# A change to a kernel

A Trainium2 kernel in raw Bass. Each change is traced through the code before it is run; then its result is given, and at the end why.

## The inputs

The reference program's inputs, by name, type and shape:

~~~text
x: float32 [64, 64, 1024]
cond_512: float32 [64, 128]
L0_cond_weights: float32 [4, 64, 64, 3]
L0_cond_biases: float32 [4, 64]
L0_cond_mod_w: float32 [4, 64, 128]
L0_cond_mod_b: float32 [4, 64]
L1_cond_weights: float32 [4, 64, 64, 3]
L1_cond_biases: float32 [4, 64]
L1_cond_mod_w: float32 [4, 64, 128]
L1_cond_mod_b: float32 [4, 64]
L2_cond_weights: float32 [4, 64, 64, 3]
L2_cond_biases: float32 [4, 64]
L2_cond_mod_w: float32 [4, 64, 128]
L2_cond_mod_b: float32 [4, 64]
L3_cond_weights: float32 [4, 64, 64, 3]
L3_cond_biases: float32 [4, 64]
L3_cond_mod_w: float32 [4, 64, 128]
L3_cond_mod_b: float32 [4, 64]
~~~

## The kernel

This version passes the check below. Parts that the changes do not touch are left out, as marked.

~~~python
from contextlib import ExitStack
import numpy as np
import concourse.bass as bass
from concourse import mybir
F32 = mybir.dt.float32
F32R = mybir.dt.float32r
ALU = mybir.AluOpType
ACT = mybir.ActivationFunctionType
IDENT = ACT.Identity
NB, C, L, SD = 64, 64, 1024, 128
NBLK, NLAY, K = 4, 4, 3
NL = NBLK * NLAY
SCALE = 1.0 / float(np.sqrt(C * K ** 2))
EPS = 1e-8
M = L // 2
XW = M + 1
ZPAD = 2
GS = 8
NG = NB // GS
NR = 3
QS = 4
STEPS = [(2 * (p // (2 * NBLK)) + p % 2, (p // 2) % NBLK) for p in range(NG * NBLK)]
NS = len(STEPS)
NN = NS * GS
NQ = NN // QS
# ... lines 26 to 33 stand in the diff
def blur_table():
    t = np.zeros((2 * C, NJ * K), np.float32)
    for half in range(2):
        for j in range(NJ):
            for c in range(K):
                i = 2 * j - 8 - half + 4 + c
                if -6 <= 2 * j - 8 - half <= 2 and 0 <= i < 7:
                    t[half * C:(half + 1) * C, j * K + c] = ALLBLUR[i] / 32.0
    return t
def build(nc, x, style, weights, biases, mod_w, mod_b, ident_d, coef_d, out):
    ctx = ExitStack()
    with ctx:
        def sb(name, shape, dt=F32):
            return ctx.enter_context(nc.sbuf_tensor(name, shape, dt))
# ... lines 48 to 64 stand in the diff
        xh = [sb(f"xh{i}", [128, XW + 1], F32R) for i in range(2)]
# ... lines 66 to 81 stand in the diff
        b1 = sb("b1", [C, GS, 2, 9])
        b2 = sb("b2", [C, GS, 2, 8])
        ye = sb("ye", [C, GS, 2, 8])
        se = sb("se", [C, GS, 2, 8])
        ve = sb("ve", [C, GS, 2, 5])
        oe = sb("oe", [128, GS, 2, 2])
        en = sb("en", [128, 2, GS, 2])
        def xcols(lo, n):
            return X[:, 2 * GS:3 * GS, :].rearrange("p s m -> p (s m)")[:, lo:lo + n]
        LC = NLAY * C
        wnat = xcols(0, NL * C * K)[0:C].rearrange("p (l w) -> p l w", l=NL)
        wsq = xcols(0, LC * K)[C:128].rearrange("p (l t c) -> p l t c", l=NLAY, t=K)
        wsum = wsq[:, :, 0, :]
        ssq = xcols(LC * K, LC)[C:128].rearrange("p (l b) -> p l b", l=NLAY)
        sall, dall, var, tmp = (xcols(NL * C * K + i * LC, LC).rearrange("p (l b) -> p l b", l=NLAY) for i in range(4))
        mwn = ot[0][:, :].rearrange("p (l d) -> p l d", l=NL // 2)
        mwT = ot[0][:, :].rearrange("p (l c) -> p l c", l=NL)
        rf = [ot[1][:, i * NJ * C:(i + 1) * NJ * C].rearrange("p (j c) -> p j c", j=NJ) for i in range(2)]
        ident = ot[1][:, 2 * NJ * C:2 * NJ * C + 128]
# ... lines 101 to 106 stand in the diff
        coef = misc[:, 2 * NB + 2 * NL:2 * NB + 2 * NL + NJ * K]
        bv = xcols(LC * K + LC, 2 * NB)[C:128].rearrange("p (i b) -> p i b", i=2)
        s = {n: sem(f"s_{n}") for n in [
# ... lines 110 to 118 stand in the diff
        s_raw = [sem(f"s_raw{i}") for i in range(2)]
        s_out = [sem(f"s_out{i}") for i in range(2)]
        def where(n):
            st, i = divmod(n, GS)
            g, k = STEPS[st]
            return st, k, g * GS + i, (g % NR) * GS + i
# ... lines 125 to 132 left out
        def v_at(n):
            q, i = divmod(n + V_LEAD, QS)
            return q if i == 0 and 0 <= q < NQ else None
        def g_at(n):
            q, i = divmod(n + G_LEAD, QS)
            return q if i == 0 and 0 <= q < NQ else None
# ... lines 139 to 143 left out
        def setup_at(n):
            if n < -4:
                return 0, (9 + n,)
            k, i = n // (2 * GS) + 1, n % (2 * GS)
            return (k, SETUP_SLOTS.get(i, ())) if 0 <= n and k < NBLK else (None, ())
        FIRST = -V_LEAD
        block = ctx.enter_context(nc.Block())
        def load_weights(engine, k):
            engine.dma_start(mwn[:, 2 * k:2 * k + 2, :],
                             mod_w[k].rearrange("(a l) c d -> (l c) a d", l=2)).then_inc(s_w[k], 16)
            engine.dma_start(wnat[:, 4 * k:4 * k + 4, :], weights[k].rearrange("l o i t -> o l (i t)")).then_inc(s_w[k], 16)
            engine.dma_start(w1nat[:, k, :], weights[k][1].rearrange("o i t -> o (i t)")).then_inc(s_w[k], 16)
        @block.sync
        def _(sp):
            def load(b):
# ... lines 159 to 161 left out
                else:
                    sp.wait_ge(s["z0"], 1)
# ... lines 164 to 173 left out
            for k in range(NBLK):
                sp.dma_start(vecn[4 * k:4 * k + 4, :], mod_b[k]).then_inc(s["c_small"], 16)
                sp.dma_start(vecn[NL + 4 * k:NL + 4 * k + 4, :], biases[k]).then_inc(s["c_small"], 16)
# ... lines 177 to 186 left out
            for i in range(2):
                sp.wait_ge(s_out[i], 16 * (NB // 4))
        @block.tensor
        def _(pe):
            fl = ps[:, EP:EP + 2, :].rearrange("p k n -> p (k n)")
            def twice(at, n, a, b, first=True, last=True):
                for h in range(2):
                    m = pe.matmul(fl[h * C:(h + 1) * C, at:at + n], a, b, start=first, stop=last, skip_group_check=True)
                return m
            def setup(k, stage):
                if stage == 0:
                    pe.wait_ge(s_w[k], 48)
                    if k >= 1:
# ... lines 200 to 209 stand in the diff
                    pe.wait_ge(s["wT"], k + 1)
                    for l in range(NLAY):
                        m = twice(l * NB, NB, mwT[:, 4 * k + l, :], styleT)
                    m.then_inc(s["Sp"], 1)
# ... lines 214 to 225 stand in the diff
                    pe.wait_ge(s["bv2"], k + 1)
# ... lines 227 to 233 stand in the diff
            for h in range(2):
                m = pe.matmul(ps[h * C:(h + 1) * C, 0, NB:NB + 2 * NL], vecn, ident[0:2 * NL, 0:2 * NL],
                              start=True, stop=True, skip_group_check=True)
            m.then_inc(s["tr0"], 1)
            for stage in range(3):
                if stage == 1:
                    pe.wait_ge(s["vec"], 1)
                setup(0, stage)
            pe.wait_ge(s["z0"], 3)
            def products(out_ap, ah, al, bh, bl, first, last):
# ... lines 244 to 249 stand in the diff
                if i == 0:
                    pe.wait_ge(s["w0l"], q + 1)
                if n >= 2:
                    pe.wait_ge(s["zlo"], n - 1)
                for d in range(2):
                    w = slice(d * 128, d * 128 + 128)
                    m = products(ps[:, ZP + b, :], w0h[q % 2][:, i, w], w0l[q % 2][:, i, w],
                                 xh[b][:, d:d + M], xl[b][:, d:d + M], d == 0, d == 1)
                m.then_inc(s["conv0"], 1)
            def convg(n):
                q, i, b = n // QS, n % QS, n % 2
                pe.wait_ge(s["zlo"], n + 1)
                if i % 2 == 0:
                    pe.wait_ge(s["gl"], 2 * q + 1 + i // 2)
                if n >= 2:
# ... lines 265 to 285 stand in the diff
                pe.wait_ge(s["rt"], k + 1)
                seen = set()
                for jw in range(NJ - 1):
                    for sg in range(4):
                        for o in range(3):
                            if 4 * sg - 2 * o - 6 != 2 * jw - 8:
# ... lines 292 to 301 stand in the diff
                k = STEPS[st][1]
                bank = EP + stage % 2
                started = min(NBLK, (st - 1) // 2 + 2)
                if stage < 3:
                    pe.wait_ge(s[("sq", "tabs" if st % 2 == 0 else "var", "bv2")[stage]], started)
                base = ps[0:C, bank, :]
                if stage == 0:
# ... lines 309 to 315 stand in the diff
                    pe.wait_ge(s["ze"], st + 1)
                    even = base[:, 0:GS * 12].rearrange("p (s e t) -> p s e t", s=GS, e=2)
                    odd = base[:, GS * 12:GS * 22].rearrange("p (s e t) -> p s e t", s=GS, e=2)
                    w1 = w1nat[:, k, :].rearrange("p (i t) -> p i t", t=K)
                    pe.matmul(even, w1[:, :, 0], ze[:, :, :, 1:7], start=True, stop=False, skip_group_check=True)
                    pe.matmul(even, w1[:, :, 2], ze[:, :, :, 0:6], start=False, stop=True, skip_group_check=True)
                    pe.matmul(odd, w1[:, :, 1], ze[:, :, :, 1:6], start=False, stop=True,
                              skip_group_check=True).then_inc(s["uE"], 1)
                elif stage == 2:
# ... lines 325 to 331 stand in the diff
                    pe.wait_ge(s["ve"], st + 1)
# ... lines 333 to 339 stand in the diff
                if 0 <= n + 1 < NN:
                    conv0(n + 1)
                k, stages = setup_at(n)
                for stage in stages:
                    if stage in range(5):
                        setup(k, stage)
                if g_at(n) is not None:
                    g_products(g_at(n))
# ... lines 348 to 357 left out
        def _(act):
            load_weights(act, 0)
            fl = ps[:, EP:EP + 2, :].rearrange("p k n -> p (k n)")
            def xcopy(b):
                act.wait_ge(s_raw[b % 2], 32 * (b // 2 + 1))
                if b >= NR * GS:
                    act.wait_ge(s["xnew"], nth(b - NR * GS, NBLK - 1) + 1)
                    act.wait_ge(s["eap"], nth(b - NR * GS, NBLK - 1) // GS)
                sl = (b // GS % NR) * GS + b % GS
                act.activation(X[:, sl, :], raw[b % 2][:, 0:2 * XW:2], ACT.Copy).then_inc(s["xcopy"], 1)
# ... lines 368 to 375 stand in the diff
                    if k == 0:
                        act.wait_ge(s["z0"], 2)
# ... lines 378 to 386 stand in the diff
            for stage in range(3):
                setup(0, stage)
            act.wait_ge(s["z0"], 3)
            def xhi(n):
                st, k, b, sl = where(n)
                if k == 0:
                    act.wait_ge(s["xcopy"], b + 1)
                else:
                    act.wait_ge(s["xnew"], n - 2 * GS + 1)
                    act.wait_ge(s["eap"], st - 1)
                if n >= 2:
                    act.wait_ge(s["conv0"], n - 1)
                act.activation(xh[n % 2][:, 0:XW], X[:, sl, :], IDENT, bias=Bk[:, k, b:b + 1]).then_inc(s["xhi"], 1)
            def zhi(n):
                st, k, b, sl = where(n)
                act.wait_ge(s["conv0"], n + 1)
                if n >= 2:
                    act.wait_ge(s["convg"], n - 1)
                act.activation(zh[n % 2][:, ZPAD:ZPAD + M], ps[:, ZP + n % 2, :], IDENT,
                               bias=tab["bz"][:, k, b:b + 1]).then_inc(s["zhi"], 1)
            def xb(n):
                st, k, b, sl = where(n)
                act.wait_ge(s["xlo"], n + 1)
                act.wait_ge(s["en"], st + 1)
                act.activation(X[:, sl, :], X[:, sl, :], IDENT, bias=Bk[:, NBLK, b:b + 1]).then_inc(s["xb"], 1)
            def w0hi(q):
# ... lines 413 to 428 stand in the diff
                    act.wait_ge(s["G"], q)
# ... lines 430 to 439 stand in the diff
                if 0 <= n + 2 < NN:
                    xhi(n + 2)
                if g_at(n - 2) is not None:
                    ghi(g_at(n - 2))
                if v_at(n - 1) is not None:
                    vhi(v_at(n - 1))
                k, stages = setup_at(n)
                for stage in stages:
                    if stage in (0, 1, 2):
                        setup(k, stage)
                if n >= 0 and where(n)[1] == NBLK - 1:
                    xb(n)
                if n >= 0 and loads_at(n) is not None:
# ... lines 453 to 458 stand in the diff
        def _(dve):
            chain = [0]
            def link(ins):
                chain[0] += 1
                ins.then_inc(s["dve_set"], 1)
                dve.wait_ge(s["dve_set"], chain[0])
            def bc(a, n):
                return a.unsqueeze(2).broadcast_to([a.shape[0], a.shape[1], n])
            fl = ps[:, EP:EP + 2, :].rearrange("p k n -> p (k n)")
            def setup(k, stage):
                T = {n: t[:, k, :] for n, t in tab.items()}
                mb, bi = vec[:, 4 * k:4 * k + 4], [vec[:, NL + 4 * k + l:NL + 4 * k + l + 1] for l in range(NLAY)]
                def ch(a):
# ... lines 472 to 479 stand in the diff
                    dve.wait_ge(s["Sp"], k + 1)
                    link(dve.tensor_tensor(sall, fl[:, 0:4 * NB].rearrange("p (l b) -> p l b", l=NLAY), bc(mb, NB), ALU.add))
                    dve.tensor_tensor(ssq, sall[C:128], sall[C:128], ALU.mult).then_inc(s["sq"], 1)
                elif stage == 2:
                    dve.wait_ge(s["Dp"], k + 1)
                    dve.tensor_scalar(var, fl[:, 512:512 + 4 * NB].rearrange("p (l b) -> p l b", l=NLAY),
                                      SCALE * SCALE, EPS, ALU.mult, ALU.add).then_inc(s["var"], 1)
# ... lines 487 to 494 left out
                elif stage == "tables":
                    dve.scalar_tensor_tensor(tmp[:, 0, :], var[:, 0, :], 1.0 / (SCALE * SCALE), dall[:, 0, :],
                                             ALU.mult, ALU.mult)
                    dve.tensor_copy(T["S0"], sall[:, 0, :])
                    dve.tensor_tensor(T["T1"], dall[:, 0, :], dall[:, 1, :], ALU.mult)
                    dve.tensor_tensor(T["E1"], sall[:, 2, :], sall[:, 1, :], ALU.mult)
                    dve.tensor_tensor(T["E2"], sall[:, 3, :], dall[:, 2, :], ALU.mult)
                    dve.tensor_copy(T["D3"], dall[:, 3, :])
                    dve.tensor_tensor(T["ub"], sall[:, 2, :], ch(bi[1]), ALU.mult)
                    link(dve.tensor_tensor(T["sbb"], sall[:, 3, :], ch(bi[2]), ALU.mult))
                    link(dve.tensor_tensor(T["bz"], tmp[:, 0, :], ch(bi[0]), ALU.mult))
# ... lines 506 to 518 stand in the diff
                    dve.wait_ge(s["bp1"], k + 1)
                    link(dve.tensor_tensor(bv[:, 1, :], fl[C:128, 0:NB], T["E2"][C:128], ALU.mult))
                    dve.tensor_tensor(bv[:, 1, :], bv[:, 1, :], T["sbb"][C:128], ALU.add).then_inc(s["bv2"], 1)
                else:
                    dve.wait_ge(s["bp2"], k + 1)
# ... lines 524 to 538 stand in the diff
                st, k, b, sl = where(n)
                dve.wait_ge(s["xhi"], n + 1)
                dve.scalar_tensor_tensor(xl[n % 2][:, 0:XW], X[:, sl, :], Bk[:, k, b:b + 1],
                                         xh[n % 2][:, 0:XW].bitcast(F32), ALU.add, ALU.subtract).then_inc(s["xlo"], 1)
            def zlo(n):
                st, k, b, sl = where(n)
                dve.wait_ge(s["zhi"], n + 1)
                dve.scalar_tensor_tensor(zl[n % 2][:, ZPAD:ZPAD + M], ps[:, ZP + n % 2, :], tab["bz"][:, k, b:b + 1],
                                         zh[n % 2][:, ZPAD:ZPAD + M].bitcast(F32), ALU.add, ALU.subtract) \
                    .then_inc(s["zlo"], 1)
            def xnew(n):
                st, k, b, sl = where(n)
                dve.wait_ge(s["convg"], n + 1)
                dve.wait_ge(s["en"], st + 1)
                o = ps[:, OP + n % 2, :]
                if k < NBLK - 1:
                    dve.scalar_tensor_tensor(X[:, sl, 1:M], o[:, 1:M], tab["D3"][:, k, b:b + 1], X[:, sl, 1:M],
                                             ALU.mult, ALU.add).then_inc(s["xnew"], 1)
# ... lines 557 to 564 left out
                dve.scalar_tensor_tensor(t[:, 2:L - 2:2], o[C:128, 1:M - 1], tab["D3"][C:128, k, b:b + 1],
                                         X[C:128, sl, 1:M - 1], ALU.mult, ALU.add).then_inc(s["xnew"], 1)
            def vfull(q):
                st, k, b, sl = where(q * QS)
                dve.wait_ge(s["V"], q + 1)
                if q >= 1:
                    dve.wait_ge(s["vl"], q)
                e = tab["E1"][:, k, b:b + QS].unsqueeze(1).unsqueeze(3).broadcast_to([128, 3, QS, C])
                pv = ps[:, VG:VG + 2, :].rearrange("p k (o s c) -> p (k o) s c", s=QS, c=C)[:, 0:3]
# ... lines 574 to 581 stand in the diff
                    dve.wait_ge(s["G"], q + 1)
                    if q >= 1:
                        dve.wait_ge(s["gl"], 2 * q)
                pg = ps[:, VG:VG + 2, :].rearrange("p k (o s c) -> p s (k o) c", s=QS, c=C)
                for row in ((0, 1), (0, 1))[part]:
                    if part == 0:
                        src, dst = pg[0:C], gp[row * C:row * C + C, :, row:8:2, :]
                        t1, ns = tab["T1"][0:C, k, b:b + QS], 4
                    else:
                        src, dst = pg[C:128, :, 1:4], gp[row * C:row * C + C, :, 1 + row:6 + row:2, :]
                        t1, ns = tab["T1"][C:128, k, b:b + QS], 3
                    t1 = t1.unsqueeze(2).unsqueeze(3).broadcast_to([C, QS, ns, C])
# ... lines 594 to 603 stand in the diff
                b = g * GS
                base = ps[0:C, EP + stage % 2, :]
                def t(name, n):
                    return tab[name][0:C, k, b:b + GS].unsqueeze(2).unsqueeze(3).broadcast_to([C, GS, 2, n])
                if stage == 0:
                    dve.wait_ge(s["zE"], st + 1)
                    dve.tensor_tensor(ze[:, :, :, 1:6], base[:, 0:GS * 10].rearrange("p (s e t) -> p s e t", s=GS, e=2),
                                      t("bz", 5), ALU.add).then_inc(s["zv"], 1)
                elif stage == 1:
# ... lines 613 to 615 left out
                    dve.tensor_tensor(ue[:, :, :, 2:12:2], base[:, GS * 12:GS * 22].rearrange("p (s e t) -> p s e t", s=GS, e=2),
                                      t("E1", 5), ALU.mult).then_inc(s["uv"], 1)
                elif stage == 2:
                    dve.wait_ge(s["sE"], st + 1)
                    sv_ = base[:, 0:GS * 12].rearrange("p (s e t) -> p s e t", s=GS, e=2)
                    for e in range(2):
                        ins = dve.scalar_tensor_tensor(se[:, :, e, 2 - 2 * e:8 - 2 * e], sv_[:, :, e, :], 0.25,
                                                       tab["E2"][0:C, k, b:b + GS].unsqueeze(2).broadcast_to([C, GS, 6]),
                                                       ALU.mult, ALU.mult)
                    ins.then_inc(s["sv"], 1)
# ... lines 626 to 632 left out
            for n in range(FIRST, NN):
# ... lines 634 to 639 left out
                if v_at(n - 1) is not None:
                    vlo(v_at(n - 1))
                k, stages = setup_at(n)
                for stage in stages:
                    setup(k, stage)
                st, stage = edge_at(n)
                if st is not None:
# ... lines 647 to 652 stand in the diff
                    if g_at(n - part) is not None:
                        gplace(g_at(n - part), part)
            xnew(NN - 1)
        @block.gpsimd
        def _(pool):
            counts, open_ = {"gl": 2}, {}
            def sig(ins, name="chp", by=1):
                ins.then_inc(s[name], by)
                counts[name] = open_[name] = counts.get(name, 0) + by
            def fence():
                for name, n in open_.items():
                    pool.wait_ge(s[name], n)
                open_.clear()
            def link(ins):
                sig(ins)
                fence()
            for r in raw:
                sig(pool.memset(r[0:C, 0:1], 0.0))
                sig(pool.memset(r[0:C, L + 1:L + 2], 0.0))
                fence()
                link(pool.memset(r[C:128, L:L + 2], 0.0))
            for a in (xe, ze, ue, ye, se):
# ... lines 675 to 699 stand in the diff
                pool.wait_ge(s["w03"], k + 1)
                if q >= 1:
                    pool.wait_ge(s["V"], q)
# ... lines 703 to 718 stand in the diff
                return X[:, (g % NR) * GS:(g % NR + 1) * GS, :]
            def edge_x(st):
                g, k = STEPS[st]
# ... lines 722 to 724 left out
                else:
                    pool.wait_ge(s["xnew"], GS * (st - 1))
                    pool.wait_ge(s["eap"], st - 1)
                if st >= 1:
                    pool.wait_ge(s["zE"], st)
                xv = x_ends(st)
                for e in range(2):
                    lo, hi = (slice(1, 4), slice(0, 3)) if e == 0 else (slice(M - 2, M + 1), slice(M - 3, M))
                    at = 1 - e
# ... lines 734 to 739 left out
                sig(pool.tensor_tensor(xf, xf, tab["S0"][0:C, k, b:b + GS].unsqueeze(2).broadcast_to([C, GS, 14]),
                                   ALU.mult), "xe")
# ... lines 742 to 748 left out
            def blur(dst, src, n, off, last, name):
                a1, a2 = b1[:, :, :, 0:n + 2], b2[:, :, :, 0:n + 1]
                for e in range(2):
                    o = off[e]
                    ins = pool.tensor_tensor(a1[:, :, e, :], src[:, :, e, o:o + n + 2], src[:, :, e, o + 1:o + n + 3], ALU.add)
# ... lines 754 to 756 left out
                for e in range(2):
                    o = last[e]
                    ins = pool.tensor_tensor(dst[:, :, e, o:o + n], b2[:, :, e, 0:n], b2[:, :, e, 1:n + 1], ALU.add)
# ... lines 760 to 768 left out
            def edge_s(st):
# ... lines 770 to 772 left out
                for e in range(2):
                    sv_ = se[:, :, e, 2 - 2 * e:8 - 2 * e]
                    ins = pool.tensor_tensor(sv_, sv_, tab["sbb"][0:C, k, b:b + GS].unsqueeze(2).broadcast_to([C, GS, 6]), ALU.add)
# ... lines 776 to 778 left out
            def edge_o(st):
                g, k = STEPS[st]
                b = g * GS
                xv = x_ends(st)
# ... lines 783 to 788 left out
                ins = pool.tensor_tensor(ev[C:128], oe[C:128, :, :, 0], xv[C:128, :, 0:M:M - 1], ALU.add)
                if k == NBLK - 1:
                    link(ins)
                    ins = pool.tensor_tensor(ev, ev, Bk[:, NBLK, b:b + GS].unsqueeze(2).broadcast_to([128, GS, 2]), ALU.add)
                sig(ins, "en")
                fence()
            def edge_apply(st):
                g, k = STEPS[st]
                b = g * GS
                pool.wait_ge(s["xnew"], GS * (st + 1))
                xv, ev = x_ends(st), en[:, st % 2, :, :]
# ... lines 800 to 808 stand in the diff
            def finish(n):
                st, k, b, sl = where(n)
                pool.wait_ge(s["en"], st + 1)
# ... lines 812 to 815 left out
                ev = en[:, st % 2, b % GS, :]
                fence()
                link(pool.tensor_copy(t[:, 0:L - 1:L - 2], ev[C:128]))
# ... lines 819 to 845 stand in the diff
    import concourse.bacc as bacc
    from concourse.bass_utils import run_bass_kernel_spmd
    nc = bacc.Bacc("TRN2", target_bir_lowering=False, num_devices=1)
# ... lines 849 to 864 left out
~~~

## The check

Each version is built for the chip and then run in the instruction-level simulator with its race detector on. The run must end, and the outputs must be finite and agree with the reference within bounds. A version can fail by a data race, a semaphore race, a deadlock, NaN or inf, wrong values, a read of memory that it has not written, or a refusal by the build. The simulator fills memory that was never written with NaN and refuses most reads of bytes that still belong to an earlier tile.

## Change 1, to the kernel above

~~~diff
--- before.py
+++ after.py
@@ -26,8 +26,9 @@
 V_LEAD, G_LEAD = 6, 4
 EDGE_SLOTS = (3, 4, 6, 7)
 SETUP_SLOTS = {0: (0,), 1: (1,), 2: (2,), 3: ("newton",), 4: ("tables",), 5: (3,), 6: ("R0",), 7: ("R1",), 8: (4,),
-               9: ("R2",), 10: ("R3",)}
+               9: ("R2", "W2"), 10: ("R3",)}
 FIRST_COPIES = {-6: (0, 4), -5: (4, 8), -3: (8, 10), -2: (10, 12), -1: (12, 14), 0: (14, 16)}
+LT = {0: 0, 2: 1, 3: 2}
 NJ = 7
 ALLBLUR = [1, 6, 15, 20, 15, 6, 1]
 ZP, OP, VG, EP = 0, 2, 4, 6
@@ -48,17 +49,19 @@
         def sem(name):
             return ctx.enter_context(nc.semaphore(name))
         ps = ctx.enter_context(nc.psum_tensor("ps", [128, 8, 512], F32))
-        wT = sb("wT", [128, NL, K, C])
+        wT = sb("wT", [128, NBLK, 3, K, C])
         w1nat = sb("w1nat", [C, NBLK, C * K])
         w0f = sb("w0f", [128, NBLK, 4, C])
         w3f = sb("w3f", [128, NBLK, 2, C])
-        w2l = sb("w2l", [128, NBLK, 4, C])
+        w2h = sb("w2h", [128, NBLK, 4, C], F32R)
+        w2l = sb("w2l", [128, NBLK, 4, C], F32R)
+        w2d = sb("w2d", [128, NBLK, 4, C], F32R)
         rh = sb("rh", [128, NBLK, NJ, C], F32R)
         rl = sb("rl", [128, NBLK, NJ, C], F32R)
+        rd = sb("rd", [128, NBLK, NJ - 2, C], F32R)
         names = ["S0", "T1", "bz", "E1", "E2", "D3", "ub", "sbb", "c3"]
         tab = {n: sb(f"t_{n}", [128, NBLK, NB]) for n in names}
         Bk = sb("Bk", [128, NBLK + 1, NB])
-        nBk = sb("nBk", [128, NBLK + 1, NB])
         X = sb("X", [128, NR * GS, XW])
         raw = [sb(f"raw{i}", [128, 2 * XW]) for i in range(2)]
         ot = [sb(f"ot{i}", [128, L]) for i in range(2)]
@@ -66,16 +69,17 @@
         xl = [sb(f"xl{i}", [128, XW + 1], F32R) for i in range(2)]
         zh = [sb(f"zh{i}", [128, M + 4], F32R) for i in range(2)]
         zl = [sb(f"zl{i}", [128, M + 4], F32R) for i in range(2)]
-        w0q = sb("w0q", [128, QS, 4 * C])
         w0h = [sb(f"w0h{i}", [128, QS, 4 * C], F32R) for i in range(2)]
         w0l = [sb(f"w0l{i}", [128, QS, 4 * C], F32R) for i in range(2)]
         w3q = sb("w3q", [128, 2, QS, C])
+        w3h = sb("w3h", [128, 2, QS, C], F32R)
+        w3l = sb("w3l", [128, QS, C], F32R)
         vf = sb("vf", [128, 3, QS, C])
         vh = sb("vh", [128, 3, QS, C], F32R)
-        vl = sb("vl", [128, 3, QS, C], F32R)
+        vl = sb("vl", [128, 2, QS, C], F32R)
         gp = sb("gp", [128, QS, 8, C])
-        gh = [sb(f"gh{i}", [128, QS, 8, C], F32R) for i in range(2)]
-        gl = [sb(f"gl{i}", [128, QS, 8, C], F32R) for i in range(2)]
+        gh = [sb(f"gh{i}", [128, QS // 2, 8, C], F32R) for i in range(3)]
+        gl = [sb(f"gl{i}", [128, QS // 2, 8, C], F32R) for i in range(3)]
         xe = sb("xe", [C, GS, 2, 7])
         ze = sb("ze", [C, GS, 2, 7])
         ue = sb("ue", [C, GS, 2, 13])
@@ -101,6 +105,7 @@
         style_n = ot[1][0:NB, 0:SD]
         vecn = ot[1][0:2 * NL, SD:SD + C]
         misc = sb("misc", [128, 2 * NB + 2 * NL + NJ * K])
+        w1T = sb("w1T", [128, K, C])
         styleT = misc[:, 0:NB]
         beta = misc[:, NB:2 * NB]
         vec = misc[:, 2 * NB:2 * NB + 2 * NL]
@@ -110,9 +115,9 @@
             "c_small",
             "tr0", "vec",
             "tr", "wT", "Sp", "sq", "Dp", "var", "rcp", "sqrt", "bp1", "bv1", "bv2", "bp2", "tabs", "w03",
-            "rt", "wl", "dve_set", "z0",
+            "rt", "w2h", "w2l", "dve_set", "z0",
             "xcopy", "xhi", "xlo", "conv0", "zhi", "zlo", "convg", "xnew",
-            "w3q", "w0q", "w0h", "w0l", "V", "vf", "vh", "vl", "G", "gp", "gh", "gl",
+            "w3q", "w0h", "w3h", "w3l", "w0l", "V", "vf", "vh", "vl", "G", "gp", "gh", "gl",
             "xe", "zE", "zv", "ze", "uE", "uv", "ye", "sE", "sv", "ve", "oE", "ov", "en", "eap",
             "xb", "oed", "chv", "chp", "cha"]}
         s_w = [sem(f"s_w{k}") for k in range(NBLK)]
@@ -200,10 +205,10 @@
                         pe.wait_ge(s["ov"], 2 * k - 1)
                     for j in range(2):
                         pe.transpose(fl[:, j * 128:j * 128 + 128], mwn[:, 2 * k + j, :], ident)
-                    for l in range(NLAY):
+                    for at, l in enumerate((0, 2, 3, 1)):
                         w = wnat[:, 4 * k + l, :].rearrange("p (i t) -> p i t", t=K)
                         for t in range(K):
-                            a = 4 * C + (l * K + t) * C
+                            a = 4 * C + (at * K + t) * C
                             m = twice(a, C, w[:, :, t], ident[0:C, 0:C])
                     m.then_inc(s["tr"], 1)
                 elif stage == 1:
@@ -214,12 +219,12 @@
                 elif stage == 2:
                     pe.wait_ge(s["sq"], k + 1)
                     for l in range(NLAY):
-                        m = twice(512 + l * NB, NB, wsum[:, l, :], ssq[:, l, :])
+                        m = twice(512 + l * NB, NB, wsum[:, 3 if l == 1 else LT[l], :], ssq[:, l, :])
                     m.then_inc(s["Dp"], 1)
                 elif stage == 3:
                     pe.wait_ge(s["bv1"], k + 1)
                     for t in range(K):
-                        m = pe.matmul(fl[C:128, 0:NB], wT[C:128, 4 * k + 2, t, :], bv[:, 0, :],
+                        m = pe.matmul(fl[C:128, 0:NB], wT[C:128, k, LT[2], t, :], bv[:, 0, :],
                                       start=(t == 0), stop=(t == K - 1), skip_group_check=True)
                     m.then_inc(s["bp1"], 1)
                 else:
@@ -227,7 +232,7 @@
                     if k >= 1:
                         pe.wait_ge(s["ov"], 2 * k)
                     for t in range(K):
-                        m = twice(512, NB, wT[C:128, 4 * k + 3, t, :], bv[:, 1, :], t == 0, t == K - 1)
+                        m = twice(512, NB, wT[C:128, k, LT[3], t, :], bv[:, 1, :], t == 0, t == K - 1)
                     m.then_inc(s["bp2"], 1)
             pe.wait_ge(s["c_small"], (3 + 2 * NBLK) * 16)
             pe.transpose(ps[:, 0, 0:NB], style_n, ident[0:NB, 0:NB])
@@ -244,6 +249,9 @@
                 pe.matmul(out_ap, ah, bh, start=first, stop=False, skip_group_check=True)
                 pe.matmul(out_ap, ah, bl, start=False, stop=False, skip_group_check=True)
                 return pe.matmul(out_ap, al, bh, start=False, stop=last, skip_group_check=True)
+            def stacked(out_ap, ah, al, b, first, last):
+                pe.matmul(out_ap, ah, b, start=first, stop=False, skip_group_check=True)
+                return pe.matmul(out_ap, al, b[0:C], start=False, stop=last, skip_group_check=True)
             def conv0(n):
                 q, i, b = n // QS, n % QS, n % 2
                 pe.wait_ge(s["xlo"], n + 1)
@@ -265,21 +273,22 @@
                     pe.wait_ge(s["xnew"], n - 1)
                 for j, d in enumerate((1, 0, -1, -2)):
                     c = slice(ZPAD + d, ZPAD + d + M)
-                    m = products(ps[:, OP + b, :], gh[q % 2][:, i, 2 * j:2 * j + 2, :], gl[q % 2][:, i, 2 * j:2 * j + 2, :],
+                    m = products(ps[:, OP + b, :], gh[n // 2 % 3][:, n % 2, 2 * j:2 * j + 2, :], gl[n // 2 % 3][:, n % 2, 2 * j:2 * j + 2, :],
                                  zh[b][:, c], zl[b][:, c], j == 0, j == 3)
                 m.then_inc(s["convg"], 1)
             def v_products(q):
                 k = STEPS[q * QS // GS][1]
-                pe.wait_ge(s["w3q"], q + 1)
-                pe.wait_ge(s["wl"], k + 1)
+                pe.wait_ge(s["w3l"], q + 1)
+                pe.wait_ge(s["w2l"], k + 1)
                 if q >= 1:
                     pe.wait_ge(s["gp"], q)
                 a = ps[:, VG, :].rearrange("p (o s c) -> p o s c", o=2, s=QS)
-                l0, l2 = w2l[:, k, 0:2, :], w2l[:, k, 2:4, :]
-                pe.matmul(a, l0, w3q[:, :, :, :], start=True, stop=False, skip_group_check=True)
-                pe.matmul(a[:, 1], l2, w3q[:, 0, :, :], start=False, stop=True, skip_group_check=True)
-                pe.matmul(ps[:, VG + 1, 0:QS * C].rearrange("p (s c) -> p s c", s=QS), l2, w3q[:, 1, :, :],
-                          start=True, stop=True, skip_group_check=True).then_inc(s["V"], 1)
+                b = ps[:, VG + 1, 0:QS * C].rearrange("p (s c) -> p s c", s=QS)
+                for o, c, first in ((a[:, 0], slice(0, 2), True), (a[:, 1], slice(2, 4), False)):
+                    products(o, w2h[:, k, c, :], w2l[:, k, c, :], w3h[:, 0], w3l[:, :, :], first, False)
+                for o, c, first in ((a[:, 1], slice(0, 2), False), (b, slice(2, 4), True)):
+                    m = stacked(o, w2d[:, k, c, :], w2l[0:C, k, c, :], w3h[:, 1], first, True)
+                m.then_inc(s["V"], 1)
             def g_products(q):
                 k = STEPS[q * QS // GS][1]
                 pe.wait_ge(s["vl"], q + 1)
@@ -292,10 +301,16 @@
                                 continue
                             sr = 3 - sg
                             bank, at = VG + sr // 2, (sr % 2) * QS * C
-                            m = products(ps[:, bank, at:at + QS * C],
-                                         rh[:, k, jw:jw + 2, :], rl[:, k, jw:jw + 2, :],
-                                         vh[:, o, :, :], vl[:, o, :, :],
-                                         bank not in seen, False)
+                            first = bank not in seen
+                            if o < 2:
+                                m = products(ps[:, bank, at:at + QS * C],
+                                             rh[:, k, jw:jw + 2, :], rl[:, k, jw:jw + 2, :],
+                                             vh[:, o, :, :], vl[:, o, :, :], first, False)
+                            else:
+                                w = 2 if sg < 3 else 1
+                                m = stacked(ps[0:w * C, bank, at:at + QS * C],
+                                            rd[:, k, jw - 1:jw - 1 + w, :], rl[0:C, k, jw:jw + w, :],
+                                            vh[:, 2, :, :], first, False)
                             seen.add(bank)
                 m.then_inc(s["G"], 1)
             def edge(st, stage):
@@ -309,7 +324,7 @@
                     pe.wait_ge(s["xe"], st + 1)
                     o = base[:, 0:GS * 10].rearrange("p (s e t) -> p s e t", s=GS, e=2)
                     for t in range(K):
-                        m = pe.matmul(o, wT[0:C, 4 * k, t, :], xe[:, :, :, t:t + 5], start=(t == 0), stop=(t == K - 1),
+                        m = pe.matmul(o, wT[0:C, k, LT[0], t, :], xe[:, :, :, t:t + 5], start=(t == 0), stop=(t == K - 1),
                                       skip_group_check=True)
                     m.then_inc(s["zE"], 1)
                 elif stage == 1:
@@ -325,7 +340,7 @@
                     pe.wait_ge(s["ye"], st + 1)
                     o = base[:, 0:GS * 12].rearrange("p (s e t) -> p s e t", s=GS, e=2)
                     for t in range(K):
-                        m = pe.matmul(o, wT[0:C, 4 * k + 2, t, :], ye[:, :, :, t:t + 6], start=(t == 0),
+                        m = pe.matmul(o, wT[0:C, k, LT[2], t, :], ye[:, :, :, t:t + 6], start=(t == 0),
                                       stop=(t == K - 1), skip_group_check=True)
                     m.then_inc(s["sE"], 1)
                 else:
@@ -333,7 +348,7 @@
                     for h in range(2):
                         o = ps[h * C:(h + 1) * C, bank, 0:GS * 4].rearrange("p (s e t) -> p s e t", s=GS, e=2)
                         for t in range(K):
-                            m = pe.matmul(o, wT[0:C, 4 * k + 3, t, :], ve[:, :, :, t:t + 3:2], start=(t == 0),
+                            m = pe.matmul(o, wT[0:C, k, LT[3], t, :], ve[:, :, :, t:t + 3:2], start=(t == 0),
                                           stop=(t == K - 1), skip_group_check=True)
                     m.then_inc(s["oE"], 1)
             for n in range(FIRST, NN):
@@ -368,8 +383,10 @@
             def setup(k, stage):
                 if stage == 0:
                     act.wait_ge(s["tr"], k + 1)
+                    act.wait_ge(s["rt"], k)
                     act.activation(mwT[:, 4 * k:4 * k + 4, :].rearrange("p l c -> p (l c)"), fl[:, 0:4 * C], ACT.Copy)
-                    act.activation(wT[:, 4 * k:4 * k + 4, :, :].rearrange("p l t c -> p (l t c)"), fl[:, 4 * C:16 * C],
+                    act.activation(wT[:, k, :, :, :].rearrange("p l t c -> p (l t c)"), fl[:, 4 * C:4 * C + 3 * K * C], ACT.Copy)
+                    act.activation(w1T[:, :, :].rearrange("p t c -> p (t c)"), fl[:, 4 * C + 3 * K * C:16 * C],
                                    ACT.Copy).then_inc(s["wT"], 1)
                 elif stage == 1:
                     act.wait_ge(s["wT"], k + 1)
@@ -378,9 +395,14 @@
                     lo, hi = slice(0, C), slice(C, 128)
                     for h, dst, l, t in ((lo, w0f[:, k, 0], 0, 0), (lo, w0f[:, k, 2], 0, 2), (lo, w0f[:, k, 3], 0, 1),
                                          (hi, w0f[:, k, 0], 0, 1), (hi, w0f[:, k, 1], 0, 0), (hi, w0f[:, k, 3], 0, 2),
-                                         (lo, w3f[:, k, 0], 3, 0), (lo, w3f[:, k, 1], 3, 2), (hi, w3f[:, k, 0], 3, 1)):
-                        ins = act.activation(dst[h], wT[h, 4 * k + l, t, :], ACT.Copy)
+                                         (lo, w3f[:, k, 0], 3, 0), (lo, w3f[:, k, 1], 3, 2), (hi, w3f[:, k, 0], 3, 1),
+                                         (hi, w3f[:, k, 1], 3, 2)):
+                        ins = act.activation(dst[h], wT[h, k, LT[l], t, :], ACT.Copy)
                     ins.then_inc(s["w03"], 1)
+                    w = wnat[:, 4 * k + 2, :].rearrange("p (i t) -> p t i", t=K)
+                    for dst in (w2h[lo, k, 0:3], w2h[hi, k, 1:4], w2d[lo, k, 0:3], w2d[hi, k, 0:3]):
+                        ins = act.activation(dst, w, ACT.Copy)
+                    ins.then_inc(s["w2h"], 1)
                 elif stage == 2:
                     act.wait_ge(s["rcp"], k + 1)
                     act.activation(dall, tmp, ACT.Sqrt).then_inc(s["sqrt"], 1)
@@ -413,16 +435,17 @@
                 st, k, b, sl = where(q * QS)
                 act.wait_ge(s["bv1"], k + 1)
                 act.wait_ge(s["w03"], k + 1)
-                if q >= 1:
-                    act.wait_ge(s["w0l"], q)
-                for i in range(QS):
-                    ins = act.activation(w0q[:, i, :], w0f[:, k, :, :].rearrange("p j c -> p (j c)"), ACT.Copy,
-                                         scale=tab["S0"][:, k, b + i:b + i + 1])
-                ins.then_inc(s["w0q"], 1)
-                act.wait_ge(s["w0q"], q + 1)
                 if q >= 2:
                     act.wait_ge(s["conv0"], QS * (q - 1))
-                act.activation(w0h[q % 2][:, :, :], w0q[:, :, :], ACT.Copy).then_inc(s["w0h"], 1)
+                for i in range(QS):
+                    ins = act.activation(w0h[q % 2][:, i, :], w0f[:, k, :, :].rearrange("p j c -> p (j c)"), ACT.Copy,
+                                         scale=tab["S0"][:, k, b + i:b + i + 1])
+                ins.then_inc(s["w0h"], 1)
+            def w3hi(q):
+                act.wait_ge(s["w3q"], q + 1)
+                if q >= 1:
+                    act.wait_ge(s["V"], q)
+                act.activation(w3h[:, :, :, :], w3q[:, :, :, :], ACT.Copy).then_inc(s["w3h"], 1)
             def vhi(q):
                 act.wait_ge(s["vf"], q + 1)
                 if q >= 1:
@@ -430,10 +453,11 @@
                 act.activation(vh[:, :, :, :], vf[:, :, :, :], ACT.Copy).then_inc(s["vh"], 1)
             def ghi(q):
                 act.wait_ge(s["gp"], q + 1)
-                if q >= 2:
-                    act.wait_ge(s["convg"], QS * (q - 1))
-                for h in (slice(0, 2), slice(2, 4)):
-                    act.activation(gh[q % 2][:, h, :, :], gp[:, h, :, :], ACT.Copy).then_inc(s["gh"], 1)
+                for h in (2 * q, 2 * q + 1):
+                    if h >= 3:
+                        act.wait_ge(s["convg"], 2 * (h - 2))
+                    act.activation(gh[h % 3][:, :, :, :], gp[:, 2 * (h % 2):2 * (h % 2) + 2, :, :], ACT.Copy).then_inc(s["gh"], 1)
+            w3hi(0)
             for n in range(FIRST, NN):
                 if 0 <= n + 1 < NN:
                     zhi(n + 1)
@@ -453,6 +477,8 @@
                     xcopy(loads_at(n))
                 for b in range(*FIRST_COPIES.get(n, (0,))):
                     xcopy(b)
+                if v_at(n + 1) is not None and v_at(n + 1) > 0:
+                    w3hi(v_at(n + 1))
                 if g_at(n) is not None:
                     w0hi(g_at(n))
         @block.vector
@@ -472,8 +498,9 @@
                     return a.broadcast_to([128, NB])
                 if stage == 0:
                     dve.wait_ge(s["wT"], k + 1)
-                    w = wT[C:128, 4 * k:4 * k + 4, :, :]
-                    link(dve.tensor_tensor(wsq, w, w, ALU.mult))
+                    w = wT[C:128, k, :, :, :]
+                    dve.tensor_tensor(wsq[:, 0:3], w, w, ALU.mult)
+                    link(dve.tensor_tensor(wsq[:, 3], w1T[C:128], w1T[C:128], ALU.mult))
                     link(dve.tensor_tensor(wsum, wsq[:, :, 0, :], wsq[:, :, 1, :], ALU.add))
                     link(dve.tensor_tensor(wsum, wsum, wsq[:, :, 2, :], ALU.add))
                 elif stage == 1:
@@ -506,13 +533,21 @@
                     dve.tensor_scalar(bv[:, 0, :], T["ub"][C:128], 2.0, None, ALU.mult).then_inc(s["bv1"], 1)
                 elif stage in ("R0", "R1", "R2"):
                     t = int(stage[1])
-                    w = wT[:, 4 * k + 1, t, :].unsqueeze(1).broadcast_to([128, NJ, C])
+                    w = w1T[:, t, :].unsqueeze(1).broadcast_to([128, NJ, C])
                     link(dve.tensor_tensor(rf[min(t, 1)], w, bc(coef.rearrange("p (j t) -> p j t", t=K)[:, :, t], C),
                                            ALU.mult))
                     if t:
                         link(dve.tensor_tensor(rf[0], rf[0], rf[1], ALU.add))
+                elif stage == "W2":
+                    dve.wait_ge(s["w2h"], k + 1)
+                    w = wnat[:, 4 * k + 2, :].rearrange("p (i t) -> p t i", t=K)
+                    hi = w2h[0:C, k, 0:3].bitcast(F32)
+                    dve.tensor_tensor(w2l[0:C, k, 0:3], w, hi, ALU.subtract)
+                    dve.tensor_tensor(w2l[C:128, k, 1:4], w, hi, ALU.subtract).then_inc(s["w2l"], 1)
                 elif stage == "R3":
                     link(dve.tensor_copy(rh[:, k, :, :], rf[0]))
+                    for h in range(2):
+                        dve.tensor_copy(rd[h * C:(h + 1) * C, k], rf[0][0:C, 1:NJ - 1])
                     dve.tensor_tensor(rl[:, k, :, :], rf[0], rh[:, k, :, :].bitcast(F32),
                                       ALU.subtract).then_inc(s["rt"], 1)
                 elif stage == 3:
@@ -524,15 +559,14 @@
                     link(dve.tensor_tensor(T["c3"], fl[:, 512:512 + NB], T["D3"], ALU.mult))
                     link(dve.tensor_tensor(beta, T["c3"], ch(bi[3]), ALU.add))
                     link(dve.tensor_scalar(T["c3"], T["c3"], -1.0, None, ALU.mult))
-                    link(dve.tensor_tensor(Bk[:, k + 1, :], Bk[:, k, :], beta, ALU.add))
-                    dve.tensor_scalar(nBk[:, k + 1, :], Bk[:, k + 1, :], -1.0, None, ALU.mult).then_inc(s["tabs"], 1)
+                    dve.tensor_tensor(Bk[:, k + 1, :], Bk[:, k, :], beta, ALU.add).then_inc(s["tabs"], 1)
             link(dve.memset(Bk[:, 0, :], 0.0))
             dve.memset(gp[:, :, :, :], 0.0)
             dve.wait_ge(s["tr0"], 1)
             link(dve.tensor_copy(styleT, ps[:, 0, 0:NB]))
             dve.tensor_copy(vec, ps[:, 0, NB:NB + 2 * NL]).then_inc(s["vec"], 1)
             dve.wait_ge(s["vec"], 1)
-            for stage in (0, 1, 2, "newton", "tables", "R0", "R1", "R2", "R3"):
+            for stage in (0, 1, 2, "newton", "tables", "W2", "R0", "R1", "R2", "R3"):
                 setup(0, stage)
             dve.wait_ge(s["z0"], 3)
             def xlo(n):
@@ -574,8 +608,9 @@
                 dve.tensor_tensor(vf[:, :, :, :], pv, e, ALU.mult).then_inc(s["vf"], 1)
             def vlo(q):
                 dve.wait_ge(s["vh"], q + 1)
-                dve.tensor_tensor(vl[:, :, :, :], vf[:, :, :, :], vh[:, :, :, :].bitcast(F32),
-                                  ALU.subtract).then_inc(s["vl"], 1)
+                hi = vh[:, :, :, :].bitcast(F32)
+                dve.tensor_tensor(vh[C:128, 2], vf[0:C, 2], hi[0:C, 2], ALU.subtract)
+                dve.tensor_tensor(vl[:, :, :, :], vf[:, 0:2], hi[:, 0:2], ALU.subtract).then_inc(s["vl"], 1)
             def gplace(q, part):
                 st, k, b, sl = where(q * QS)
                 if part == 0:
@@ -594,10 +629,18 @@
                     ins = dve.tensor_tensor(dst, src, t1, ALU.mult)
                 if part == 1:
                     ins.then_inc(s["gp"], 1)
+            def w0lo(q):
+                st, k, b, sl = where(q * QS)
+                dve.wait_ge(s["w0h"], q + 1)
+                for i in range(QS):
+                    ins = dve.scalar_tensor_tensor(w0l[q % 2][:, i, :], w0f[:, k, :, :].rearrange("p j c -> p (j c)"),
+                                                   tab["S0"][:, k, b + i:b + i + 1], w0h[q % 2][:, i, :].bitcast(F32),
+                                                   ALU.mult, ALU.subtract)
+                ins.then_inc(s["w0l"], 1)
             def glo0():
-                for j, h in enumerate((slice(0, 2), slice(2, 4))):
-                    dve.wait_ge(s["gh"], 1 + j)
-                    dve.tensor_tensor(gl[0][:, h, :, :], gp[:, h, :, :], gh[0][:, h, :, :].bitcast(F32),
+                for h in range(2):
+                    dve.wait_ge(s["gh"], h + 1)
+                    dve.tensor_tensor(gl[h][:, :, :, :], gp[:, 2 * h:2 * h + 2, :, :], gh[h][:, :, :, :].bitcast(F32),
                                       ALU.subtract).then_inc(s["gl"], 1)
             def edge(st, stage):
                 g, k = STEPS[st]
@@ -647,6 +690,8 @@
                     edge(st, stage)
                 if n == -2:
                     glo0()
+                if g_at(n - 1) is not None:
+                    w0lo(g_at(n - 1))
                 if v_at(n) is not None:
                     vfull(v_at(n))
                 for part in range(2):
@@ -675,25 +720,11 @@
                 link(pool.memset(a[:, :, :, :], 0.0))
             sig(pool.memset(w0f[:, :, :, :], 0.0), "z0")
             sig(pool.memset(w3f[:, :, :, :], 0.0), "z0")
-            link(pool.memset(w2l[:, :, :, :], 0.0))
+            for a in (w2h, w2l, w2d):
+                link(pool.memset(a[:, :, :, :].bitcast(F32), 0.0))
             for a in (zh[0], zh[1], zl[0], zl[1]):
                 link(pool.memset(a[:, :].bitcast(F32), 0.0))
             sig(pool.memset(en[:, :, :, :], 0.0), "z0")
-            def setup(k):
-                pool.wait_ge(s["wT"], k + 1)
-                fence()
-                lo, hi = slice(0, C), slice(C, 128)
-                w = wnat[:, 4 * k + 2, :].rearrange("p (i t) -> p t i", t=K)
-                moves = [(lo, w2l[lo, k, 0], w[:, 0]), (lo, w2l[lo, k, 1], w[:, 1]), (lo, w2l[lo, k, 2], w[:, 2]),
-                         (hi, w2l[hi, k, 1], w[:, 0]), (hi, w2l[hi, k, 2], w[:, 1]), (hi, w2l[hi, k, 3], w[:, 2])]
-                for half in (lo, hi):
-                    for h, dst, src in moves:
-                        if h == half:
-                            sig(pool.tensor_copy(dst, src))
-                    fence()
-                sig(pool.memset(b1[:, 0, 0, 0:1], 0.0), "wl")
-                fence()
-            setup(0)
             def w3s(q):
                 st, k, b, sl = where(q * QS)
                 pool.wait_ge(s["bv1"], k + 1)
@@ -703,16 +734,19 @@
                 e = tab["E2"][:, k, b:b + QS].unsqueeze(1).unsqueeze(3).broadcast_to([128, 2, QS, C])
                 w = w3f[:, k, :, :].unsqueeze(2).broadcast_to([128, 2, QS, C])
                 sig(pool.tensor_tensor(w3q[:, :, :, :], w, e, ALU.mult), "w3q")
-            def w0lo(q):
-                pool.wait_ge(s["w0h"], q + 1)
-                sig(pool.tensor_tensor(w0l[q % 2][:, :, :], w0q[:, :, :], w0h[q % 2][:, :, :].bitcast(F32),
-                                   ALU.subtract), "w0l")
+            def w3lo(q):
+                pool.wait_ge(s["w3h"], q + 1)
+                fence()
+                hi = w3h[:, :, :, :].bitcast(F32)
+                link(pool.tensor_tensor(w3h[C:128, 1], w3q[C:128, 1], hi[C:128, 1], ALU.subtract))
+                sig(pool.tensor_tensor(w3l[:, :, :], w3q[:, 0], hi[:, 0], ALU.subtract), "w3l")
             def glo(q):
                 if q == 0:
                     return
-                for j, h in enumerate((slice(0, 2), slice(2, 4))):
-                    pool.wait_ge(s["gh"], 2 * q + 1 + j)
-                    sig(pool.tensor_tensor(gl[q % 2][:, h, :, :], gp[:, h, :, :], gh[q % 2][:, h, :, :].bitcast(F32),
+                for h in (2 * q, 2 * q + 1):
+                    pool.wait_ge(s["gh"], h + 1)
+                    sig(pool.tensor_tensor(gl[h % 3][:, :, :, :], gp[:, 2 * (h % 2):2 * (h % 2) + 2, :, :],
+                                           gh[h % 3][:, :, :, :].bitcast(F32),
                                            ALU.subtract), "gl")
             def x_ends(st):
                 g, k = STEPS[st]
@@ -800,9 +834,9 @@
                 fence()
                 if k < NBLK - 1:
                     link(pool.tensor_copy(xv[C:128, :, 0:M:M - 1], ev[C:128]))
-                    link(pool.tensor_copy(xv[C:128, :, M], nBk[C:128, k + 1, b:b + GS]))
+                    link(pool.tensor_scalar(xv[C:128, :, M], Bk[C:128, k + 1, b:b + GS], -1.0, None, ALU.mult))
                     sig(pool.tensor_copy(xv[0:C, :, 1:M + 1:M - 1], ev[0:C]))
-                    sig(pool.tensor_copy(xv[0:C, :, 0], nBk[0:C, k + 1, b:b + GS]), "eap")
+                    sig(pool.tensor_scalar(xv[0:C, :, 0], Bk[0:C, k + 1, b:b + GS], -1.0, None, ALU.mult), "eap")
                 else:
                     sig(pool.memset(b1[:, 0, 0, 0:1], 0.0), "eap")
                 fence()
@@ -819,27 +853,26 @@
                 sig(pool.tensor_copy(t[:, 1:L:L - 2], ev[0:C]), "oed")
                 fence()
             w3s(0)
+            w3lo(0)
             for n in range(FIRST, NN):
                 st, i = divmod(n, GS)
                 if n >= 0:
                     if STEPS[st][1] == NBLK - 1:
                         finish(n)
-                    if 1 in setup_at(n)[1]:
-                        setup(setup_at(n)[0])
                 if n < 0:
                     for at, stage in ((-5, edge_x), (-4, edge_z), (-3, edge_u), (-2, edge_s), (-1, edge_o)):
                         if n == at:
                             stage(0)
                 if n >= 1 and n % GS == 1 and st >= 1:
                     edge_apply(st - 1)
-                if g_at(n) is not None:
-                    w0lo(g_at(n))
                 if n >= 0 and st + 1 < NS:
                     for at, stage in ((2, edge_x), (3, edge_z), (4, edge_u), (6, edge_s), (7, edge_o)):
                         if i == at:
                             stage(st + 1)
                 if g_at(n - 2) is not None:
                     glo(g_at(n - 2))
+                if v_at(n + 1) is not None and v_at(n + 1) > 0:
+                    w3lo(v_at(n + 1))
                 if v_at(n + 2) is not None and v_at(n + 2) > 0:
                     w3s(v_at(n + 2))
 def kernel(**inputs):
~~~

### Trace

1. The hunks in the diff's order.
 - Constants: `SETUP_SLOTS[9]` gains `"W2"`; `LT` maps layers 0, 2, 3 to 0, 1, 2.
 - SBUF: `wT` shrinks to three layers per block; `w2h`, `w2d`, `rd`, `w3h`, `w3l`, `w1T` are new; `w2l` becomes F32R; `nBk`, `w0q` go; `vl` loses a third; `gh`/`gl` become rings of three halves.
 - Semaphores: `wl`, `w0q` go; `w2h`, `w2l`, `w3h`, `w3l` are new.
 - PE: layer order in the transposes, `LT` indexing, `stacked`, `convg` indices, `v_products`, `g_products`, edge stages.
 - ACT: setup stage 0 waits `rt` and writes `w1T`; stage 1 also writes `w3f[hi,k,1]`, `w2h`, `w2d`; `w0hi`, `w3hi`, `ghi` change.
 - DVE: `wsq`, R0 to R3, `W2`, `tabs`, `vlo`, `w0lo`, `glo0`.
 - Pool: memsets of `w2h`, `w2l`, `w2d`; its `setup` and `w0lo` go; `w3lo`, `glo`, `edge_apply` change.

2. Space, per partition. Growth: `w2h`+`w2d` 8192, `rd` 5120, `w3h` 2048, `w3l` 1024, `w1T` 768, in all 17152. Shrinkage: `wT` 3072, `nBk` 1280, `w0q` 4096, `vl` 1024, `gh`+`gl` 8192, in all 17664. The total falls by 512 bytes, so the build has room.

3. Setup stage 0. The transposes now write layers 0, 2, 3, 1 at 256+192·at. ACT copies columns 256 to 831 into `wT[:,k]` and 832 to 1023 into `w1T`, so `LT` and `w1T` agree. `w1T` has one copy for all blocks: is it overwritten before R0 to R2 of the previous block have read it? `act.wait_ge(s["rt"], k)` stands first; `rt` reaches k at R3(k-1), after those reads on DVE. For k=1 that is slot 10 of k=0's initial run, for k=2 it is n=10, with stage 0 at n=16. This one closes.
 `wsq[:, 3]` holds layer 1, and `wsum[:, 3 if l == 1 else LT[l], :]` picks it.

4. Algebra of `stacked`. `w2d` holds high weights in taps 0 to 2 of both halves. `w3h[0:C,1]` is high and `w3h[C:128,1]` becomes the residue, so the first matmul gives high×(high+low), and `w2l[0:C]` against `b[0:C]` gives low×high. The residue needs `w3q[C:128,1]` to hold tap 2, which the added `(hi, w3f[:, k, 1], 3, 2)` supplies. For `g_products` at o=2, jw = 2·sg-1 = 1, 3, 5; `rd` starts at 0, 2, 4 with widths 2, 2, 1, inside its five entries. Column 6 dropped at sg=3 has 2j-8 = 4, outside the blur table, hence zero. The arithmetic holds.

5. Rings. Half h goes into slot h%3. Slot reuse at h=3 waits `convg` ≥ 2, when n=0, 1 (half 0) are done; at h=127 it waits 250, when n up to 249 (half 124) are done. `convg(n)` waits `gl` ≥ 2q+1+i//2, which is n//2+1. DVE makes the first two and `counts` starts at 2. Consistent.

6. `w3h` chain. Pool `w3s(q)` → `w3q`; ACT `w3hi(q)` waits that and `V` ≥ q; Pool `w3lo(q)` waits `w3h` ≥ q+1, links the in-place write, then raises `w3l`; PE waits `w3l` ≥ q+1. Every read has a wait behind it.

7. The removed Pool block. The earlier Pool `setup(0)` wrote `w2l` on the same engine that memset it, after the `link`; it also waited `wT` and fenced. Now ACT writes `w2h` and `w2d`, DVE writes `w2l`, and Pool still zeroes all three. Question: what holds ACT and DVE behind those memsets for k=0?
 Pool's order is `sig(pool.memset(w0f...), "z0")` (z0 to 1), `sig(pool.memset(w3f...), "z0")` (z0 to 2), then `for a in (w2h, w2l, w2d): link(pool.memset(...))`, then the `zh`/`zl` memsets, and `sig(pool.memset(en...), "z0")` (z0 to 3).
 ACT in setup stage 1 waits `wT` ≥ 1, then `if k == 0: act.wait_ge(s["z0"], 2)`. Of these memsets, that count covers `w0f` and `w3f` only. It then does `act.activation(dst, w, ACT.Copy)` into `w2h[lo, 0, 0:3]`, `w2h[hi, 0, 1:4]`, `w2d[lo, 0, 0:3]`, `w2d[hi, 0, 0:3]`. The `act.wait_ge(s["z0"], 3)` comes only after `for stage in range(3): setup(0, stage)`.

8. Is there an indirect order? ACT's `wT` is its own; `tr` comes from PE, which for k=0 waits `s_w[0]`, `c_small` and later `vec`; `vec` comes from DVE, which waits `tr0` from PE. No Pool increment past z0=2 enters this chain in the printed lines. Pool's `link` increments go to `chp`, on which only Pool waits. So the three memsets, in Pool's stream after the second z0, and ACT's copies into the same bytes are unordered. The Trainium skill has each engine run its own instruction stream, synchronised only through semaphores, and calls unsynchronised access to the same memory a real hazard.

9. DVE has the same gap. Stage `"W2"` for k=0 waits `w2h` ≥ 1 from ACT and writes `w2l[0:C, 0, 0:3]` and `w2l[C:128, 0, 1:4]`; `dve.wait_ge(s["z0"], 3)` comes after the loop of setup stages. The memset of `w2l` is therefore unordered with it as well. PE's `z0` ≥ 3 protects only the later reads, not these writes.

10. Remaining places. For k=1, `W2` runs at n=9 and PE needs `w2l` ≥ 2 for q=4, whose lead is n=10: no cycle. `W2` of k=3 reads `wnat` at n=41; the loads into that X region follow `loads_at`, whose lines are left out. `w0lo` on DVE waits `w0h` ≥ q+1, and ACT's reuse waits `conv0` ≥ 4(q-1): ordered. `edge_apply` reads `Bk` where it read `nBk`; `tabs` now rises with the `Bk` write.

11. Weighing. The layout, rings and algebra hold. The fault met first lies in the k=0 setup: Pool's memsets of `w2h`, `w2d` and `w2l` against writes by ACT and DVE behind a wait of z0 ≥ 2 that ends before those memsets. It lacks an order on every schedule, even where the memsets happen to finish early, so the race detector is expected to report it. If a memset landed late, wrong values would also follow, but the race ranks first.

Verdict before the run: it fails with a data race (chance of passing: 5 in 100).

### Result

The version failed with a data race.

~~~text
RaceCondition: Single-core race (core 0)
WRITE(w2h) without proper synchronization with prior op WRITE(w2h) which is Pool instruction #18, but this WRITE is only synchronized with Pool instructions through #17.
Prior Instruction I-16676 :  PL Memset out=[dt.float32@w2h_set:[[1024, 128], [1, 1024]]] mode=Const constant=0  update:S[s_chp]++1
Current Instruction I-9641 : ACT Activation out=[dt.float32r@w2h_set:[[1024, 64], [1, 192]]] in=[dt.float32@X_set+8592:[[12312, 64], [1, 3], [3, 64]], 0, 1, 0] func=ActivationFunctionType.Copy 
~~~

## Trying a fix

Step 7 names this fault: Pool #18 is the `w2h` memset, and ACT's wait for `z0` ≥ 2 covers Pool only through #17, the `w3f` memset. The three memsets must precede that count; moving them also closes step 9's `w2l` gap.

~~~diff
--- before.py
+++ after.py
@@ -719,8 +719,8 @@
             for a in (xe, ze, ue, ye, se):
                 link(pool.memset(a[:, :, :, :], 0.0))
+            for a in (w2h, w2l, w2d):
+                link(pool.memset(a[:, :, :, :].bitcast(F32), 0.0))
             sig(pool.memset(w0f[:, :, :, :], 0.0), "z0")
             sig(pool.memset(w3f[:, :, :, :], 0.0), "z0")
-            for a in (w2h, w2l, w2d):
-                link(pool.memset(a[:, :, :, :].bitcast(F32), 0.0))
             for a in (zh[0], zh[1], zl[0], zl[1]):
                 link(pool.memset(a[:, :].bitcast(F32), 0.0))
~~~

Each `link` waits for its memset before `w0f` is cleared, so `z0` ≥ 2 now covers all three. DVE's `W2` inherits the order through `w2h` ≥ 1. The counts of `z0` and `chp` stay the same, no space is added, and Pool waits there only on itself, so no deadlock arises. The `zh` links still fence `z0` at 2 before its third increment. The remaining risk is a second race or a wrong value that the first fault hid, likely in left-out lines. Chance of passing: 83 in 100.

The patched version passed the check.

The run confirms that the moved memsets close the race; it was not made on a chip. The patch cures the fault and keeps the whole change; it gives up that ACT's wait, and SP's wait for `z0` ≥ 1, could end before the three memsets. "must precede that count" is too strong: raising `act.wait_ge(s["z0"], 2)` to 3 would cover them too, by the `en` memset's increment. The `w2l` order was not tested alone.

## Why change 1 failed

The deciding rule, from the message and the architecture page of the Trainium skill: engines are ordered only by semaphores, and a wait covers only the work ahead of the increments it counts.

Before the change Pool itself filled `w2l`, behind the `link` of its memset.

The skill page calls unsynchronised access a real hazard: on a chip a late memset would zero k=0's weights. How often that happens was not run.

The trace in hindsight. The forecast was right, by the real cause. Steps 7 and 8 decided it, and the result bears them out for `w2h`. Step 8 is loose in setting all three memsets against ACT's copies: ACT writes only bytes of `w2h` and `w2d`, and the `w2l` memset meets the DVE write of step 9.

Step 3 is false in "slot 10 of k=0's initial run": k=0 takes `"R3"` from the tuple before `dve.wait_ge(s["z0"], 3)`, not from `SETUP_SLOTS`; `rt` still reaches 1.

Step 9's second race, DVE against the `w2l` memset, was not reported. The patched version lacks it: that memset now comes before the second `z0` increment, and `"W2"` waits on `w2h`, which ACT raises after its wait for that count.

Step 10 left the reloading of `wnat`'s region to left-out lines.

To carry over. When a write moves to another engine, find the earlier accesses to the same bytes, memsets included, and count which of them the new writer's semaphore waits really cover, directly or through another engine's waits.
